# A change to a kernel

A Trainium2 kernel in raw Bass. Each change is traced through the code before it is run; then its result is given, and at the end why.

## The inputs

From the reference program:

~~~python
kernel_name = 'mk_vit_tower_d1_tok_img768_r4_7cfedf'
~~~

The reference program's inputs, by name, type and shape:

~~~text
x: float32 [64, 12, 224, 224]
L0_tok_channel_weights: float32 [12, 192]
L0_attn_w_qkv: float32 [192, 576]
L0_attn_w_proj: float32 [192, 192]
L0_attn_b_proj: float32 [192]
L0_ffn_router_w: float32 [8, 192]
L0_ffn_w1: float32 [8, 192, 768]
L0_ffn_b1: float32 [8, 768]
L0_ffn_w2: float32 [8, 768, 192]
L0_ffn_b2: float32 [8, 192]
~~~

## The kernel

This version passes the check below. Parts that the changes do not touch are left out, as marked.

~~~python
from contextlib import ExitStack
import numpy as np
import concourse.bass as bass
from concourse import mybir
# ... lines 5 to 10 stand in the diff
AX = mybir.AxisListType
B, C, IMG, PATCH = 64, 12, 224, 16
G = IMG // PATCH
NTOK = G * G
E = 192
HEADS, HD = 12, 16
NE, FF = 8, 768
EPS = 1e-5
IPS = 4
STEPS = B // IPS
# ... lines 21 to 27 stand in the diff
HV = HD + 1
NV = HEADS * HV
ATT = E + U
KA = (ATT + 1) // 2
KB = ATT - KA
RES = E + NE
ROW = E + NE + 1
T = 512
# ... lines 36 to 45 stand in the diff
PRO = 4
TILES = 57
TAIL = (TILES - (STEPS - PRO) * TILES_PER_STEP) // TILES_PER_STEP
for _s in range(PRO, STEPS):
    assert 2 * NTOK * IPS * _s - T * (TILES_PER_STEP * (_s - PRO + 1)) > NE * (T - 1)
assert 2 * NTOK * IPS * (PRO - 1) > NE * (T - 1)
# ... lines 52 to 58 stand in the diff
    _W += _w
CONSTS = _W
def constants():
    c = np.zeros((128, CONSTS), np.float32)
    def put(name, a, rows):
        o, w = _C[name]
# ... lines 65 to 75 stand in the diff
    for i in range(U):
        for k in range(i, U):
            f = FOFF[i] + k - i
            first[i, f] = second[k, f] = 1
# ... lines 80 to 91 left out
    put("wvinit", wv, U)
    put("iota", np.tile(np.arange(NE), (128, 1)), 128)
    put("base", np.tile(np.arange(NE) * CAP, (128, 1)), 128)
    t = np.arange(NT)
    put("ids", (t % IPS) * NTOK + (t // IPS) * TOK + np.arange(TOK)[:, None], TOK)
# ... lines 97 to 106 stand in the diff
    b2_d = nc.dram_tensor("b2_d", [NE, 3, E], BF16, kind="Internal").ap()
    with ExitStack() as ctx:
        def sb(name, shape, dt=F32):
            return ctx.enter_context(nc.sbuf_tensor(name, shape, dt))
        def sem(name):
            return ctx.enter_context(nc.semaphore(name))
        ps = ctx.enter_context(nc.psum_tensor("ps", [128, 8, 512], F32))
# ... lines 114 to 124 stand in the diff
        smallr = sb("smallr", [NE, 4])
        resA = sb("resA", [KA, RES])
        resB = sb("resB", [KB, RES])
# ... lines 128 to 134 stand in the diff
        b2f = sb("b2f", [NE, 2, E])
        b2s = sb("b2s", [NE, 3, E], BF16)
        pad = sb("pad", [128, TP, ROW])
# ... lines 138 to 145 stand in the diff
        phi = sb("phi", [TOK, NT, NF])
        gts = sb("gts", [U, IPS, NF])
        phiT = sb("phiT", [NF, NT * TOK])
        gws = sb("gws", [NF, IPS, NV])
        us = sb("us", [NF, HEADS, IPS, HV])
# ... lines 151 to 167 left out
        mask = sb("mask", [TOK, (NT + 1) * NE], BF16)
        ids = sb("ids", [TOK, NT])
        base = sb("base", [128, NE])
# ... lines 171 to 178 left out
        pidx = sb("pidx", [128, NE], U32)
        pick = sb("pick", [128, 8])
        hotE = sb("hotE", [128, 3, NE])
# ... lines 182 to 209 stand in the diff
        def given(engine, name, ins):
            ins.then_inc(s_set[engine], 1)
        def set_wait(eng, engine, name):
            eng.wait_ge(s_set[engine], SETUP[engine].index(name) + 1)
        s_dve = sem("dve_step")
        s_dvs = sem("dve_setup")
        s_dvt = sem("dve_tile")
        s_pooled = sem("pooled")
        s_psum1 = sem("rows_summed")
        s_pT = sem("pT_ready")
        s_mix = sem("mix_ready")
        s_var1, s_rstd1 = sem("var1_ready"), sem("rstd1_ready")
        s_phi = sem("phi_ready")
        s_g, s_phT = sem("moments_ready"), sem("phiT_turned")
        s_gts, s_phTs = sem("moments_copied"), sem("phiT_copied")
        s_gw, s_gws = sem("gw_ready"), sem("gw_copied")
        s_u, s_us = sem("u_ready"), sem("u_copied")
        s_num, s_att = sem("num_ready"), sem("att_ready")
        s_turn, s_tA, s_tB = sem("att_turned"), sem("attT_by_act"), sem("attT_by_dve")
        s_res, s_h1 = sem("residual_ready"), sem("residual_copied")
        s_stored = sem("residual_stored")
        s_var2, s_rstd2 = sem("var2_ready"), sem("rstd2_ready")
        s_gap, s_th = sem("gap_ready"), sem("tanh_ready")
        s_mask, s_rank = sem("mask_ready"), sem("rank_ready")
        s_slots = sem("slots_ready")
        s_listed = sem("rows_listed")
# ... lines 236 to 242 stand in the diff
        s_ends = sem("list_ends_ready")
        NUMB, TURN, RESB = (1, 2, 0, 1), (2, 0, 1, 2), (0, 1, 2, 0)
        HB, XB = (3, 4, 5, 3, 4, 5), (3, 4)
        def yout(n):
            return ps[:, 6 + n // 2, (n % 2) * E:(n % 2 + 1) * E]
# ... lines 248 to 263 stand in the diff
                    elif with_step:
                        if name[0] == "Q":
                            if "Q" in handlers:
                                handlers["Q"](s, int(name[1:]))
                        elif name in handlers:
                            handlers[name](s)
        def schedule(eng, handlers, start=None, prime=None, before_tail=None):
            with eng.Fori(0, PRO) as s:
                if start:
                    start(s)
                tiles_do(eng, handlers, s=s, with_tiles=False)
            if prime:
                prime()
            with eng.Fori(PRO, STEPS - 1) as s:
                if start:
                    start(s)
                tiles_do(eng, handlers, s=s, j=(s - PRO) * TILES_PER_STEP)
            s = STEPS - 1
            tiles_do(eng, handlers, s=s, j=(s - PRO) * TILES_PER_STEP, pooling=False)
            if before_tail:
                before_tail()
            with eng.Fori(0, TAIL) as i:
                tiles_do(eng, handlers, j=i * TILES_PER_STEP + (STEPS - PRO) * TILES_PER_STEP, with_step=False)
        def wait_first(eng, signal, value):
            eng.wait_ge(signal, value)
            eng.sem_inc(s_waits, 1)
        block = ctx.enter_context(nc.Block())
        @block.sync
        def _(sp):
            sp.dma_start(cst[:], consts).then_inc(d_cst, 16)
            def load_chunk(s, k):
                sp.dma_start(xbuf[:, k % XSLOTS],
                             xv[bass.ds(s * IPS + k // 2, 1), :, CH * (k % 2):CH * (k % 2) + CH]
                             .rearrange("b p c w -> p (b c) w")).then_inc(d_x[k % XSLOTS], 16)
            def load_first(s):
# ... lines 299 to 305 stand in the diff
                (b2f[:, 0, :], b2), (padi[:], padids),
            ]
            for dst, src in weights:
# ... lines 309 to 315 stand in the diff
            sp.dma_start(out[TOKENS:TOKENS + T].rearrange("(p n) c -> p n c", n=TP),
                         pad[:, :, 0:E]).then_inc(d_pad, 16)
            set_wait(sp, "dve", "b2")
            sp.dma_start(b2_d, b2s[:]).then_inc(d_b2, 16)
# ... lines 320 to 366 stand in the diff
                tiles_do(sp, handlers, s=s, j=(s - PRO) * TILES_PER_STEP)
            s = STEPS - 1
            listed[0] = s + 1
            tiles_do(sp, handlers, s=s, j=(s - PRO) * TILES_PER_STEP, pooling=False)
            sp.wait_ge(s_ends, 1)
            for e in range(NE):
                end = sp.value_load(endi[0:1, e:e + 1], min_val=e * CAP,
                                    max_val=e * CAP + TOKENS)
                sp.dma_start(rows_d[bass.ds(end, T)].rearrange("(p n) c -> p n c", n=TP), pad[:]).then_inc(d_pad, 16)
            sp.wait_ge(d_pad, 32 + 16 * NE)
            listed[0] = STEPS + 1
            with sp.Fori(0, TAIL) as i:
                tiles_do(sp, handlers, j=i * TILES_PER_STEP + (STEPS - PRO) * TILES_PER_STEP, with_step=False)
            sp.wait_ge(s_free, 3 + TILES)
        @block.gpsimd
        def _(pool):
# ... lines 383 to 389 stand in the diff
            nc.gpsimd.memset(mask[:], 0.0)
            nc.gpsimd.memset(ones[:], 1.0)
            nc.gpsimd.memset(cwT[:, :, 0:1], 0.0)
            given("pool", "fills", nc.gpsimd.memset(nhalf[:], -0.5))
            pool.wait_ge(d_w, 16 * 9)
            set_wait(pool, "pool", "zeros")
            given("pool", "pad", nc.gpsimd.tensor_copy(pad[:, :, ROW - 1:ROW].bitcast(I32), padi[:].unsqueeze(2)))
            def S2(s):
# ... lines 398 to 400 left out
            def set_wait_once(eng):
                set_wait(eng, "pool", "fills")
            def S8(s):
                pool.wait_ge(s_var2, s + 1)
                nc.gpsimd.tensor_tensor(rstd2[:], var2[:], nhalf[:], ALU.pow).then_inc(s_rstd2, 1)
            def Q(s, q):
                if q == 0:
                    wait_first(pool, s_slots, s + 1)
                for t in (2 * q, 2 * q + 1):
                    for k in range(2):
                        pool.indirect_dma_start(
                            rows_d, bass.IndirectOffsetOnAxis(ap=sloti[:, k * NT + t:k * NT + t + 1], axis=0),
# ... lines 413 to 419 stand in the diff
                for n in range(TP):
                    pool.indirect_dma_start(
                        out, bass.IndirectOffsetOnAxis(ap=xr[:, b, n, ROW - 1:ROW].bitcast(I32), axis=0),
                        ys[:, b, n, :], None, compute_op=ALU.add).then_inc(d_add, 16)
                pool.wait_ge(d_add, j * (16 * TP) + 16 * TP)
                pool.sem_inc(s_free, 1)
            schedule(pool, {"S2": S2, "S8": S8, "Q": Q, "A": A})
        @block.scalar
        def _(act):
            copy = nc.scalar.copy
            set_wait(act, "pe", "turned")
            turned = ps[0:KH, 1, 0:4 * KA].rearrange("p (a k) -> p a k", a=4)
            copy(resT[:, 0:2, :], turned[:, 0:2, :])
            given("act", "resT", copy(resT[:, 2:4, 0:KB], turned[:, 2:4, 0:KB]))
            set_wait(act, "pe", "logits")
            copy(resA[:, E:RES], ps[0:KA, 3, 0:NE])
            given("act", "logits", copy(resB[:, E:RES], ps[0:KB, 3, NE:2 * NE]))
            set_wait(act, "pe", "values")
            given("act", "values", copy(wv3[:, :, 0:HD], ps[0:U, 4, 0:E].rearrange("p (h d) -> p h d", h=HEADS)))
# ... lines 439 to 445 stand in the diff
                    set_wait(act, "dve", f"score{h - 2}")
                given("act", f"factors{h}", copy(afac[:, h % 2], factors(h)[:, 1]))
# ... lines 448 to 454 stand in the diff
                act.wait_ge(s_phT, s + 1)
                copy(phiT[:].rearrange("p (a b) -> p a b", a=2), ps[0:NF, 1:3, 0:IPS * TOK]).then_inc(s_phTs, 1)
            def S5(s):
                act.wait_ge(s_u, s + 1)
                hh = HEADS // 2
                w = hh * IPS * HV
                copy(us[:, 0:hh].rearrange("p h i v -> p (h i v)"), ps[0:NF, 2, 0:w])
                copy(us[:, hh:HEADS].rearrange("p h i v -> p (h i v)"), ps[0:NF, 0, 0:w]).then_inc(s_us, 1)
            def S7(s):
# ... lines 464 to 467 left out
            def S8(s):
                act.wait_ge(s_stored, s + 1)
                for q in range(4):
                    act.wait_ge(s_res, s * 4 + q + 1)
                    copy(h1s[:, 2 * q:2 * q + 2, :],
                         ps[0:TOK, RESB[q], 0:2 * RES].rearrange("p (a r) -> p a r", a=2)).then_inc(s_h1, 1)
            def R(s):
                act.wait_ge(s_gap, s + 1)
# ... lines 476 to 486 stand in the diff
                act.wait_ge(s_y, j * TP + n + 1)
                if n == 1:
                    act.wait_ge(s_gate, j + 1)
# ... lines 490 to 497 stand in the diff
            ident = const("ident")
            def turn(dst, src):
                n = src.shape[0]
                return nc.tensor.transpose(dst, src, ident[0:n, 0:n])
            set_wait(pe, "dve", "router")
            for hf in range(2):
                cols = slice(hf * KH, (hf + 1) * KH)
                turn(ps[0:KH, 0, hf * C:(hf + 1) * C], cwc[:, cols])
                turn(ps[0:KH, 0, 64 + hf * NE:64 + (hf + 1) * NE], rts[:, cols])
                turn(ps[0:KH, 1, hf * KA:hf * KA + KA], resA[:, cols])
                last = turn(ps[0:KH, 1, (2 + hf) * KA:(2 + hf) * KA + KB], resB[:, cols])
# ... lines 509 to 519 stand in the diff
                for hf in range(2):
                    last = mm(ps[0:k, 3, r * NE:(r + 1) * NE], resT[:, 2 * r + hf, 0:k], rtT[:, hf, :],
                              start=hf == 0, stop=hf == 1)
            given("pe", "logits", last)
            for hf in range(2):
# ... lines 525 to 533 left out
            set_wait(pe, "act", "qk")
# ... lines 535 to 537 left out
            set_wait(pe, "dve", "amat")
# ... lines 539 to 542 left out
            set_wait(pe, "act", "bmat")
            selg = const("selg", U)
            for h in range(HEADS):
                if h >= 6:
                    set_wait(pe, "dve", f"score{h - 6}")
                for k in range(4):
                    last = mm(ps[0:NF, h % 6, k * NF:(k + 1) * NF], selg[:, k * NF:(k + 1) * NF],
                              bmat[:, h, (k % 2) * NF:(k % 2 + 1) * NF], start=True, stop=True)
# ... lines 551 to 560 stand in the diff
                pe.wait_ge(s_pT, s + 1)
                for hf in range(2):
                    last = mm(ps[0:TOK, 1, hf * 96:(hf + 1) * 96],
                              pT[:, hf * G // 2:(hf + 1) * G // 2, :].rearrange("p i j -> p (i j)"), mix,
                              start=True, stop=True)
                last.then_inc(s_mix, 1)
            def S3(s):
# ... lines 568 to 577 left out
            def S4(s):
# ... lines 579 to 584 left out
            def S5(s):
# ... lines 586 to 592 left out
            def S6(s):
# ... lines 594 to 602 left out
            def S7(s):
# ... lines 604 to 612 left out
            def S8(s):
                for q in range(4):
                    pe.wait_ge(s_tA, s * 2 + (1, 2, 2, 2)[q])
                    pe.wait_ge(s_tB, s * 2 + (1, 1, 2, 2)[q])
                    if q == 3:
                        pe.wait_ge(s_h1, s * 4 + 1)
                    for t in (2 * q, 2 * q + 1):
                        o = ps[0:TOK, RESB[q], (t % 2) * RES:(t % 2 + 1) * RES]
                        mm(o, attA[:, t * TOK:(t + 1) * TOK], resA[:], start=True, stop=False)
                        last = mm(o, attB[:, t * TOK:(t + 1) * TOK], resB[:], start=False, stop=True)
                    last.then_inc(s_res, 1)
# ... lines 624 to 658 stand in the diff
        @block.vector
        def _(dve):
            V = nc.vector
            step_links, tile_links = 21, 10
            pos_ = {"step": 0, "tile": 0}
            def mark(ins, kind="step"):
                pos_[kind] += 1
                return ins.then_inc(s_dve if kind == "step" else s_dvt, 1)
            def own(i, kind="step", alone=False):
                wait = wait_first if alone else type(dve).wait_ge
                if kind == "step":
                    wait(dve, s_dve, i * step_links + pos_["step"])
                else:
# ... lines 672 to 687 stand in the diff
                ins.then_inc(s_dvs, 1)
                dve.wait_ge(s_dvs, n_set[0])
            dve.wait_ge(d_cst, 16)
            V.tensor_copy(base[:], const("base"))
            V.tensor_copy(cons[:], const("base"))
# ... lines 693 to 697 left out
            given("dve", "cwc", V.tensor_scalar(cwc[:], cws[:], small[:, 1:2], None, ALU.add))
            link(V.tensor_reduce(smallr[:, 0:1], rts[:], AX.X, ALU.add))
            link(V.tensor_scalar(smallr[:, 1:2], smallr[:, 0:1], -1.0 / E, None, ALU.mult))
            given("dve", "router", V.tensor_scalar(rts[:], rts[:], smallr[:, 1:2], None, ALU.add))
            set_wait(dve, "pe", "turned")
# ... lines 703 to 721 stand in the diff
                link(V.tensor_tensor(atmp[:], factors(h)[:, 0], afac[:, h % 2], ALU.mult))
                given("dve", f"score{h}", V.tensor_tensor(score[:, h, :], atmp[:, 0], atmp[:, 1], ALU.add))
            set_wait(dve, "dve", f"score{HEADS - 1}")
            given("dve", "score", V.tensor_scalar(score[0:1, :, 0:1], score[0:1, :, 0:1], 0.5, None, ALU.add))
# ... lines 726 to 731 left out
            def S2(s):
# ... lines 733 to 743 left out
                V.tensor_scalar(var1[:], var1[:], EPS, None, ALU.add).then_inc(s_var1, 1)
# ... lines 745 to 751 left out
            def S4(s):
                dve.wait_ge(s_gw, s + 1)
                V.tensor_copy(gws[:].rearrange("p (a b) v -> p a (b v)", a=2), ps[0:NF, 0:2, 0:2 * NV]).then_inc(s_gws, 1)
            def S6(s):
                for q in range(4):
# ... lines 757 to 762 left out
                    V.tensor_tensor(att[:, 2 * q:2 * q + 2, 0:E].rearrange("p a (h d) -> p a h d", h=HEADS),
                                    num[:, :, :, 0:HD], bc(rden[:], HD), ALU.mult).then_inc(s_att, 1)
            def S7(s):
# ... lines 766 to 769 left out
            def S8(s):
                for q in range(4):
                    dve.wait_ge(s_h1, s * 4 + q + 1)
                    for t in (2 * q, 2 * q + 1):
                        V.bn_stats(stats[:, t, :], h1s[:, t, 0:E])
                        last = V.max(top[:, t, :], h1s[:, t, E:RES])
                mark(last)
                own(s, alone=True)
                for t in range(NT):
                    V.bn_aggr(mv[:, t, :], stats[:, t, :])
                    last = V.max_index(topi[:, t, :], top[:, t, :], h1s[:, t, E:RES])
                mark(last)
                own(s, alone=True)
                V.tensor_scalar(var2[:].unsqueeze(2), mv[:, :, 1:2], EPS, None, ALU.add).then_inc(s_var2, 1)
                V.tensor_tensor(gap[:].unsqueeze(2), top[:, :, 0:1], top[:, :, 1:2], ALU.subtract)
                mark(V.tensor_copy(idxf[:].rearrange("p k t -> p t k"), topi[:, :, 0:2]))
                own(s)
                mark(V.tensor_tensor(hot[:], bc(idxf[:].rearrange("p k t -> p (k t)"), NE),
                                     const("iota", TOK).unsqueeze(1).to_broadcast([TOK, 2 * NT, NE]), ALU.is_equal))
                own(s)
                V.tensor_tensor(mask[:, 0:NT * NE].rearrange("p (t e) -> p t e", t=NT), hot[:, 0:NT, :],
                                hot[:, NT:2 * NT, :], ALU.add).then_inc(s_mask, 1)
            def R(s):
                dve.wait_ge(s_rstd2, s + 1)
                V.tensor_tensor(gap[:], gap[:], rstd2[:], ALU.mult).then_inc(s_gap, 1)
# ... lines 795 to 805 left out
                mark(V.tensor_tensor(hotw[:], hot[:], bc(gk[:].rearrange("p k t -> p (k t)"), NE), ALU.mult))
                own(s)
                mark(V.tensor_tensor(rows[:, :, E:E + NE], hotw[:, 0:NT, :], hotw[:, NT:2 * NT, :], ALU.add))
            def S9(s):
# ... lines 810 to 819 stand in the diff
                                     pos[:].unsqueeze(1).to_broadcast([TOK, 2, NT * NE]), ALU.mult))
                own(s)
                mark(V.tensor_reduce(slotf[:], hotw[:], AX.X, ALU.add))
                own(s)
                V.tensor_copy(sloti[:], slotf[:]).then_inc(s_slots, 1)
                assert pos_["step"] == step_links, pos_
            def L(j, b, first=False):
                nb = (b + 1) % 3
# ... lines 828 to 843 left out
                then(V.scalar_tensor_tensor(out=pick[:, 4:5], in0=pick[:, 3:4], scalar=pick[:, 1:2],
                                            in1=pick[:, 2:3], op0=ALU.mult, op1=ALU.add))
                if not first:
                    dve.wait_ge(s_picked, i)
                V.tensor_copy(seli[0:1, 0:1], pick[0:1, 0:1])
# ... lines 849 to 855 stand in the diff
                                     hotE[:, nb].unsqueeze(1).to_broadcast([128, TP, NE]), ALU.mult), "tile")
# ... lines 857 to 870 stand in the diff
        "L0_ffn_w1", "L0_ffn_b1", "L0_ffn_w2", "L0_ffn_b2"]
def kernel(**inputs):
# ... lines 873 to 891 left out
~~~

## The check

Each version is built for the chip and then run in the instruction-level simulator with its race detector on. The run must end, and the outputs must be finite and agree with the reference within bounds. A version can fail by a data race, a semaphore race, a deadlock, NaN or inf, wrong values, a read of memory that it has not written, or a refusal by the build. The simulator fills memory that was never written with NaN and refuses most reads of bytes that still belong to an earlier tile. The race detector takes semaphore waits and drains, with what follows from them, as order. Queue order serves between TensorE's matmuls and transposes, except in the row-tile case below; on another engine it does not order a compute instruction's write after an earlier compute instruction's read, whatever the distance. It also counts as data races, when nothing orders them, two engines on one PSUM bank and 32-partition quadrant, reads included; two matmuls from different row tiles of one tiling mode into one bank and quadrant; and two Pool instructions in which different Q7 cores both read or both write the same 16 partitions, the cores being counted from each operand's start partition. A wait on an engine's compute instruction covers its earlier compute instructions. Most reads of SBUF or PSUM bytes last written under another tensor's name are refused, padding included.

## Change 1, to the kernel above

~~~diff
--- before.py
+++ after.py
@@ -5,6 +5,7 @@
 ALU = mybir.AluOpType
 ACT = mybir.ActivationFunctionType
 F32 = mybir.dt.float32
+F32R = mybir.dt.float32r
 BF16 = mybir.dt.bfloat16
 I32 = mybir.dt.int32
 U32 = mybir.dt.uint32
@@ -21,7 +22,6 @@
 TOK = NTOK // 2
 NT = 2 * IPS
 ROWP = IMG // 2
-CPAD = 32
 U = C + 1
 NF = U * (U + 1) // 2
 FOFF = [sum(U - a for a in range(i)) for i in range(U)]
@@ -36,10 +36,12 @@
 TP = T // 128
 MC = FF // 128
 KH = E // 2
+KB1 = E - 128
 TOKENS = B * NTOK
 CAP = TOKENS + T
 IDLE = NE * CAP
 CHUNKS = 2 * IPS
+PARTS = 2 * CHUNKS
 XSLOTS = 4
 CH = C // 2
 TILES_PER_STEP = 3
@@ -52,7 +54,8 @@
 assert TILES * T > 2 * TOKENS + NE * (T - 1)
 _C = {}
 _W = 0
-for _n, _w in (("ident", 128), ("rowsel", G), ("mixinit", 2 * IPS * C), ("self", 2 * NF), ("selg", 4 * NF),
+for _n, _w in (("ident", 128), ("rowsel", G), ("mixinit", 2 * IPS * C), ("spread", IPS * C), ("block", IPS * C),
+               ("self", 2 * NF), ("selg", 4 * NF),
                ("e00", U), ("half", NF), ("wvinit", NV), ("iota", NE), ("base", NE), ("ids", NT),
                ("tri", 128)):
     _C[_n] = (_W, _w)
@@ -65,11 +68,10 @@
         c[:rows, o:o + w] = np.asarray(a, np.float32).reshape(rows, w)
     put("ident", np.eye(128), 128)
     put("rowsel", np.arange(ROWP)[:, None] // (PATCH // 2) == np.arange(G), ROWP)
-    mix = np.zeros((128, 2 * IPS * C))
-    for i in range(IPS):
-        for k in range(C):
-            mix[CPAD * i + k, C * i + k] = 1
-    put("mixinit", mix, 128)
+    w = IPS * C
+    put("mixinit", np.eye(w, 2 * w), w)
+    put("spread", np.tile(np.eye(C), (1, IPS)), C)
+    put("block", np.kron(np.eye(IPS), np.ones((C, C))), w)
     first = np.zeros((U, NF))
     second = np.zeros((U, NF))
     once = np.ones(NF)
@@ -97,10 +99,12 @@
     put("tri", np.arange(TOK)[:, None] < np.where(np.arange(128) < TOK, np.arange(128), 0), TOK)
     pad = np.arange(TOKENS, TOKENS + T, dtype=np.int32).reshape(128, TP)
     return c, pad
+STEP_ALONE = ("S1 S2 P0 P1 P2 S3 S4 P3 P4 S5 S6 P5 S7 P6 P7 S8 P8 P9 R P10 P11 P12 P13 P14 P15 S9 "
+              "Q0 Q1 Q2 Q3").split()
 ORDER = [
-    "L S1 M0 S2 M1 P0 M2 P1 S3 M3 M4 S4 M5 X S5 N0 N1 S6 N2 P2 N3 A".split(),
-    "L M0 S7 M1 P3 M2 S8 M3 P4 M4 M5 X R N0 P5 N1 N2 N3 A".split(),
-    "L S9 Q0 M0 M1 Q1 V P6 M2 M3 Q2 M4 M5 Q3 X N0 P7 N1 N2 N3 A".split(),
+    "L S1 M0 S2 M1 Z P0 M2 P1 M3 K S3 P2 M4 M5 W X S4 N0 P3 N1 S5 N2 P4 N3 S6 A".split(),
+    "L M0 P5 M1 Z S7 P6 M2 M3 K P7 M4 S8 M5 W X P8 N0 P9 N1 N2 P10 R N3 A".split(),
+    "L S9 Q0 M0 P11 M1 Z P12 M2 Q1 M3 K P13 M4 M5 Q2 W X P14 N0 Q3 N1 P15 N2 N3 A".split(),
 ]
 def vit_layer(nc, x, cw, w_qkv, w_proj, b_proj, router, w1, b1, w2, b2, consts, padids, out):
     rows_d = nc.dram_tensor("rows_d", [IDLE + T, ROW], F32, kind="Internal").ap()
@@ -114,11 +118,11 @@
         cst = sb("cst", [128, CONSTS])
         tri = sb("tri", [TOK, 128], BF16)
         ones = sb("ones", [TOK, 128], BF16)
-        mix = cst[:, _C["mixinit"][0]:_C["mixinit"][0] + 2 * IPS * C]
+        mix = cst[0:IPS * C, _C["mixinit"][0]:_C["mixinit"][0] + 2 * IPS * C]
+        gram = sb("gram", [C, C + IPS * C])
         cws = sb("cws", [C, E])
         cwc = sb("cwc", [C, E])
         cwT = sb("cwT", [KH, 2, U])
-        wqkv = sb("wqkv", [KH, 2, 3 * E])
         rts = sb("rts", [NE, E])
         rtT = sb("rtT", [KH, 2, NE])
         small = sb("small", [C, 4])
@@ -128,7 +132,6 @@
         resT = sb("resT", [KH, 4, KA])
         qk = sb("qk", [HD, 2, HEADS, U])
         amat = sb("amat", [U, HEADS, U])
-        bmat = sb("bmat", [U, HEADS, 2 * NF])
         afac = sb("afac", [NF, 2, 2, NF])
         atmp = sb("atmp", [NF, 2, NF])
         score = sb("score", [NF, HEADS, NF])
@@ -138,8 +141,8 @@
         padi = sb("padi", [128, TP], I32)
         nhalf = sb("nhalf", [TOK, NT])
         xbuf = sb("xbuf", [ROWP, XSLOTS, CH, 2 * IMG])
-        red = sb("red", [ROWP, IPS, CPAD, G])
-        pT = sb("pT", [128, G, G])
+        red = sb("red", [ROWP, IPS, C, G])
+        pT = sb("pT", [IPS * C, G, G])
         prod = sb("prod", [TOK, NT, C])
         var1 = sb("var1", [TOK, NT])
         rstd1 = sb("rstd1", [TOK, NT])
@@ -182,28 +185,39 @@
         tmpE = sb("tmpE", [128, NE])
         seli = sb("seli", [1, 2], I32)
         xr = sb("xr", [128, 3, TP, ROW])
-        w1s = sb("w1s", [KH, 3, 2, FF])
-        w2s = sb("w2s", [128, 3, MC, E])
+        w1r = sb("w1r", [128, 2, FF])
+        w1h = sb("w1h", [128, 2, FF], F32R)
+        w1l = sb("w1l", [128, 2, FF], F32R)
+        w2r = sb("w2r", [128, MC, E])
+        w2h = sb("w2h", [128, MC, E], F32R)
+        w2l = sb("w2l", [128, MC, E], F32R)
         b1s = sb("b1s", [128, 3, MC])
         b2t = sb("b2t", [3, 3, E], BF16)
-        xT = sb("xT", [KH, 2, T])
-        hT = sb("hT", [128, MC, T])
+        xh = sb("xh", [128, T], F32R)
+        xl = sb("xl", [128, T], F32R)
+        xb = sb("xb", [128, T], F32R)
+        hf = sb("hf", [128, 2, T])
+        hh = sb("hh", [128, MC, T], F32R)
+        hl = sb("hl", [128, MC, T], F32R)
         gmul = sb("gmul", [128, TP, NE])
         gate = sb("gate", [128, 3, TP])
         ys = sb("ys", [128, 3, TP, E])
+        bmat = ys[0:U].rearrange("p a n e -> p (a n e)")[:, 0:HEADS * 2 * NF].rearrange("p (h f) -> p h f", h=HEADS)
+        wqkv = w1r[0:KH].rearrange("p a f -> p (a f)")[:, 0:2 * 3 * E].rearrange("p (a f) -> p a f", a=2)
         def const(name, rows=128):
             o, w = _C[name]
             return cst[0:rows, o:o + w]
         d_cst, d_w, d_b2, d_pad = sem("d_cst"), sem("d_w"), sem("d_b2"), sem("d_pad")
         d_x = [sem(f"d_x{i}") for i in range(XSLOTS)]
         d_h1, d_scat, d_add = sem("d_h1"), sem("d_scat"), sem("d_add")
-        d_tile = [sem(f"d_tile{i}") for i in range(3)]
+        d_rows = [sem(f"d_rows{i}") for i in range(3)]
+        d_w1, d_w2 = sem("d_w1"), sem("d_w2")
         SETUP = {
             "pool": ["zeros", "fills", "pad"],
-            "dve": ["copies", "cwc", "router", "cwT", "rtT", "mix", "amat"]
+            "dve": ["copies", "cwc", "router", "cwT", "rtT", "gram", "wide", "mix", "amat"]
                    + [f"score{h}" for h in range(HEADS)] + ["score", "b2"],
             "act": ["resT", "logits", "values", "qk", "bmat"] + [f"factors{h}" for h in range(HEADS)],
-            "pe": ["turned", "gram", "logits", "values", "qk", "amat", "bmat"]
+            "pe": ["turned", "gram", "wide", "blocks", "logits", "values", "qk", "amat", "bmat"]
                   + [f"factors{h}" for h in range(HEADS)],
         }
         s_set = {e: sem(f"set_{e}") for e in SETUP}
@@ -236,7 +250,9 @@
         s_pick, s_picked = sem("tile_picked"), sem("pick_read")
         s_free = sem("tile_buffers_free")
         s_xt, s_xa, s_xd = sem("rows_turned"), sem("xT_by_act"), sem("xT_by_dve")
-        s_h, s_hT = sem("hidden_ready"), sem("hidden_gelu")
+        s_w1h, s_w1l = sem("w1_high_ready"), sem("w1_low_ready")
+        s_w2h, s_w2l = sem("w2_high_ready"), sem("w2_low_ready")
+        s_h, s_hT, s_hl = sem("hidden_ready"), sem("hidden_gelu"), sem("hidden_low_ready")
         s_y, s_ys = sem("y_ready"), sem("y_scaled")
         s_gate = sem("gate_ready")
         s_waits = sem("waits_passed")
@@ -248,16 +264,16 @@
         def factors(h):
             return ps[0:NF, h % 6, 0:4 * NF].rearrange("p (a b f) -> p b a f", a=2, b=2)
         def tile_landed(j, buf):
-            return (j - buf) * 32 + 96
+            return (j - buf) * 16 + 48
         wv3 = const("wvinit", U).rearrange("p (h v) -> p h v", h=HEADS)
         xv = x.rearrange("b c (p r) w -> b p c (r w)", r=2)
         outv = out[0:TOKENS].rearrange("(b h p) e -> b p h e", h=2, p=TOK)
         def tiles_do(eng, handlers, s=None, j=None, with_tiles=True, with_step=True, pooling=True):
-            for b, names in enumerate(ORDER):
+            for b, names in enumerate(ORDER if with_tiles else [STEP_ALONE]):
                 for name in names:
-                    if name in ("L", "X", "A") or name[0] in "MN":
+                    if name[0] in "LZKMWXNA":
                         if with_tiles and name[0] in handlers:
-                            handlers[name[0]](j + b, b, *[int(n) for n in name[1:]])
+                            handlers[name[0]](j + b, b, *([int(name[1:])] if name[1:] else []))
                     elif name[0] == "P":
                         if with_step and pooling and "P" in handlers:
                             handlers["P"](s, int(name[1:]))
@@ -299,7 +315,7 @@
                 for k in range(XSLOTS):
                     load_chunk(s, k)
             weights = [
-                (cws[:], cw), (wqkv[:], w_qkv.rearrange("(h p) f -> p h f", p=KH)), (rts[:], router),
+                (cws[:], cw), (wqkv, w_qkv.rearrange("(h p) f -> p h f", p=KH)), (rts[:], router),
                 (resA[:, 0:E], w_proj[0:KA]), (resB[0:E - KA, 0:E], w_proj[KA:E]),
                 (resB[E - KA:E - KA + C, 0:E], cw),
                 (resB[E - KA + C:KB, 0:E], b_proj.rearrange("(a e) -> a e", a=1)),
@@ -309,7 +325,7 @@
                 sp.dma_start(dst, src).then_inc(d_w, 16)
             load_first(0)
             for k in range(XSLOTS, CHUNKS):
-                sp.wait_ge(s_pooled, k - XSLOTS + 1)
+                sp.wait_ge(s_pooled, 2 * (k - XSLOTS) + 2)
                 load_chunk(0, k)
             set_wait(sp, "pool", "pad")
             sp.dma_start(rows_d[IDLE:IDLE + T].rearrange("(p n) c -> p n c", n=TP), pad[:]).then_inc(d_pad, 16)
@@ -320,47 +336,50 @@
             sp.wait_ge(d_b2, 16)
             sp.wait_ge(d_pad, 32)
             def start(s):
-                sp.wait_ge(s_pooled, s * CHUNKS + CHUNKS)
+                sp.wait_ge(s_pooled, s * PARTS + PARTS)
                 load_first(s + 1)
-            def P(s, k):
-                if k < XSLOTS:
-                    sp.wait_ge(s_pooled, s * CHUNKS + CHUNKS + k + 1)
-                    load_chunk(s + 1, k + XSLOTS)
-            def load_tile(j, buf, listed):
+            def P(s, p):
+                if p % 2 and p // 2 < XSLOTS:
+                    sp.wait_ge(s_pooled, s * PARTS + PARTS + p + 1)
+                    load_chunk(s + 1, p // 2 + XSLOTS)
+            def load_tile(j, buf, listed, first=False):
                 wait_first(sp, s_pick, j + 1)
                 e = sp.value_load(seli[0:1, 0:1], min_val=0, max_val=NE - 1)
                 row = sp.value_load(seli[0:1, 1:2], min_val=0, max_val=IDLE)
                 sp.sem_inc(s_picked, 1)
+                if not first:
+                    sp.wait_ge(s_w1l, j)
+                for dst, src in ((w1r[:, 0], w1[bass.ds(e, 1), 0:128]), (w1r[0:KB1, 1], w1[bass.ds(e, 1), 128:E]),
+                                 (w1r[KB1:128, 1], w1[bass.ds(e, 1), 128:E])):
+                    sp.dma_start(dst, src.rearrange("b p f -> p (b f)")).then_inc(d_w1, 16)
                 sp.wait_ge(s_free, j + 1)
                 sp.wait_ge(s_listed, listed)
-                w = d_tile[buf]
+                w = d_rows[buf]
                 sp.dma_start(xr[:, buf], rows_d[bass.ds(row, T)]
                              .rearrange("(p n) c -> p n c", n=TP)).then_inc(w, 16)
-                for hf in range(2):
-                    sp.dma_start(w1s[:, buf, hf], w1[bass.ds(e, 1), hf * KH:(hf + 1) * KH]
-                                 .rearrange("b p f -> p (b f)")).then_inc(w, 16)
-                sp.dma_start(w2s[:, buf], w2[bass.ds(e, 1)]
-                             .rearrange("b (m p) f -> p (b m) f", p=128)).then_inc(w, 16)
                 sp.dma_start(b1s[:, buf], b1[bass.ds(e, 1)]
                              .rearrange("b p m -> p (b m)")).then_inc(w, 16)
                 sp.dma_start(b2t[:, buf], b2_d[bass.ds(e, 1)]
                              .rearrange("b k c -> k (b c)")).then_inc(w, 16)
-            listed = [None]
+                return e
+            def load_w2(e):
+                sp.dma_start(w2r[:], w2[bass.ds(e, 1)].rearrange("b (m p) f -> p (b m) f", p=128)).then_inc(d_w2, 16)
+            listed, expert = [None], [None]
             def L(j, b):
-                load_tile(j + 1, (b + 1) % 3, listed[0])
-            def S9(s):
+                expert[0] = load_tile(j + 1, (b + 1) % 3, listed[0])
+            def K(j, b):
+                sp.wait_ge(s_w2l, j + 1)
+                load_w2(expert[0])
+            def S8(s):
                 sp.wait_ge(s_h1, s * IPS + IPS)
                 for hf in range(2):
                     sp.dma_start(outv[bass.ds(s * IPS, IPS), :, hf].rearrange("b p e -> p b e"),
                                  h1s[:, hf * IPS:(hf + 1) * IPS, 0:E]).then_inc(d_h1, 16)
-            def V(s):
-                sp.wait_ge(d_h1, s * 32 + 32)
-                sp.sem_inc(s_stored, 1)
-            handlers = {"P": P, "L": L, "S9": S9, "V": V}
+            handlers = {"P": P, "L": L, "K": K, "S8": S8}
             with sp.Fori(0, PRO) as s:
                 start(s)
                 tiles_do(sp, handlers, s=s, with_tiles=False)
-            load_tile(0, 0, PRO + 1)
+            load_w2(load_tile(0, 0, PRO + 1, first=True))
             with sp.Fori(PRO, STEPS - 1) as s:
                 start(s)
                 listed[0] = s + 1
@@ -383,7 +402,6 @@
             pool.sem_inc(s_stored, 1)
             pool.sem_inc(s_listed, 1)
             pool.sem_inc(s_free, 3)
-            nc.gpsimd.memset(red[:], 0.0)
             given("pool", "zeros", nc.gpsimd.memset(pad[:], 0.0))
             nc.gpsimd.memset(phi[:, :, 0:1], 1.0)
             nc.gpsimd.memset(att[:, :, ATT - 1:ATT], 1.0)
@@ -413,7 +431,8 @@
                             rows[:, t, :], None).then_inc(d_scat, 16)
                 if q == 3:
                     pool.wait_ge(d_scat, s * (32 * NT) + 32 * NT)
-                    pool.wait_ge(s_stored, s + 2)
+                    pool.wait_ge(d_h1, s * 32 + 32)
+                    pool.sem_inc(s_stored, 1)
                     pool.sem_inc(s_listed, 1)
             def A(j, b):
                 wait_first(pool, s_ys, j * TP + TP)
@@ -439,7 +458,7 @@
             set_wait(act, "pe", "qk")
             given("act", "qk", copy(qk[:].rearrange("p a h u -> p (a h u)"), ps[0:HD, 5, 0:2 * HEADS * U]))
             set_wait(act, "pe", "bmat")
-            given("act", "bmat", copy(bmat[:].rearrange("p (a b) f -> p a (b f)", b=2), ps[0:U, 0:6, 0:4 * NF]))
+            given("act", "bmat", copy(bmat.rearrange("p (a b) f -> p a (b f)", b=2), ps[0:U, 0:6, 0:4 * NF]))
             for h in range(HEADS):
                 set_wait(act, "pe", f"factors{h}")
                 if h >= 2:
@@ -448,7 +467,7 @@
             def S1(s):
                 act.wait_ge(s_psum1, s + 1)
                 copy(pT[:].rearrange("p i j -> p j i"),
-                     ps[:, 0, 0:NTOK].rearrange("p (j i) -> p j i", j=G)).then_inc(s_pT, 1)
+                     ps[0:IPS * C, 0, 0:NTOK].rearrange("p (j i) -> p j i", j=G)).then_inc(s_pT, 1)
             def S3(s):
                 act.wait_ge(s_g, s + 1)
                 copy(gts[:].rearrange("p i f -> p (i f)"), ps[0:U, 0, 0:IPS * NF]).then_inc(s_gts, 1)
@@ -476,11 +495,24 @@
                 nc.scalar.activation(th[:], gap[:], ACT.Tanh, scale=0.5).then_inc(s_th, 1)
             def M(j, b, m):
                 act.wait_ge(s_h, j * MC + m + 1)
-                nc.scalar.activation(hT[:, m, :], ps[:, HB[m], :], ACT.Gelu,
-                                     bias=b1s[:, b, m:m + 1]).then_inc(s_hT, 1)
+                if m >= 2:
+                    act.wait_ge(s_hl, j * MC + m - 1)
+                for dst in (hh[:, m, :], hf[:, m % 2, :]):
+                    last = nc.scalar.activation(dst, ps[:, HB[m], :], ACT.Gelu, bias=b1s[:, b, m:m + 1])
+                last.then_inc(s_hT, 1)
+            def W(j, b, first=False):
+                if not first:
+                    act.wait_ge(s_h, j * MC + MC)
+                act.wait_ge(d_w1, j * 48 + 96)
+                copy(w1h[:].rearrange("p a f -> p (a f)"), w1r[:].rearrange("p a f -> p (a f)")).then_inc(s_w1h, 1)
+            def Z(j, b):
+                act.wait_ge(d_w2, j * 16 + 16)
+                copy(w2h[:].rearrange("p a f -> p (a f)"), w2r[:].rearrange("p a f -> p (a f)")).then_inc(s_w2h, 1)
             def X(j, b):
                 act.wait_ge(s_xt, j * 2 + 3)
-                copy(xT[:, 0, :], ps[0:KH, XB[0], :]).then_inc(s_xa, 1)
+                copy(xh[:], ps[:, XB[0], :]).then_inc(s_xa, 1)
+                act.wait_ge(s_xt, j * 2 + 4)
+                copy(xb[KB1:128], ps[KB1:128, XB[1], :]).then_inc(s_xa, 1)
             def N(j, b, n):
                 if n % 2 == 0:
                     return
@@ -490,8 +522,11 @@
                 for i in (n - 1, n):
                     nc.scalar.activation(ys[:, b, i, :], yout(i), ACT.Copy,
                                          scale=gate[:, b, i:i + 1]).then_inc(s_ys, 1)
-            schedule(act, {"S1": S1, "S3": S3, "S5": S5, "S7": S7, "S8": S8, "R": R, "M": M, "X": X, "N": N},
-                     prime=lambda: X(-1, -1))
+            def prime():
+                W(-1, -1, first=True)
+                X(-1, -1)
+            schedule(act, {"S1": S1, "S3": S3, "S5": S5, "S7": S7, "S8": S8, "R": R, "M": M, "W": W, "Z": Z,
+                           "X": X, "N": N}, prime=prime)
         @block.tensor
         def _(pe):
             mm = nc.tensor.matmul
@@ -509,11 +544,15 @@
             given("pe", "turned", last)
             set_wait(pe, "pool", "fills")
             set_wait(pe, "dve", "cwT")
-            for i in range(IPS):
-                for hf in range(2):
-                    last = mm(ps[CPAD * i:CPAD * i + C, 2, 0:C], cwT[:, hf, 1:U], cwT[:, hf, 1:U],
-                              start=hf == 0, stop=hf == 1)
+            for hf in range(2):
+                last = mm(ps[0:C, 2, 0:C], cwT[:, hf, 1:U], cwT[:, hf, 1:U], start=hf == 0, stop=hf == 1)
             given("pe", "gram", last)
+            set_wait(pe, "dve", "gram")
+            given("pe", "wide", mm(ps[0:C, 2, 64:64 + IPS * C], gram[:, 0:C], const("spread", C),
+                                   start=True, stop=True))
+            set_wait(pe, "dve", "wide")
+            given("pe", "blocks", mm(ps[0:IPS * C, 2, 128:128 + IPS * C], const("spread", C), gram[:, C:C + IPS * C],
+                                     start=True, stop=True))
             set_wait(pe, "dve", "rtT")
             set_wait(pe, "act", "resT")
             for r, k in ((0, KA), (1, KB)):
@@ -551,10 +590,10 @@
                 given("pe", f"factors{h}", last)
             set_wait(pe, "dve", "b2")
             def S1(s):
-                pe.wait_ge(s_pooled, s * CHUNKS + CHUNKS)
+                pe.wait_ge(s_pooled, s * PARTS + PARTS)
                 lhs = red[:].rearrange("p i c j -> p (i c) j")
                 for jj in range(G):
-                    last = mm(ps[:, 0, jj * G:(jj + 1) * G], lhs[:, :, jj], const("rowsel", ROWP),
+                    last = mm(ps[0:IPS * C, 0, jj * G:(jj + 1) * G], lhs[:, :, jj], const("rowsel", ROWP),
                               start=True, stop=True)
                 last.then_inc(s_psum1, 1)
             def S2(s):
@@ -624,35 +663,40 @@
             def S9(s):
                 pe.wait_ge(s_mask, s + 1)
                 w = (NT + 1) * NE
-                mm(ps[:, 1, 0:w], tri[:], mask[:], start=True, stop=False)
+                mm(ps[:, 2, 0:w], tri[:], mask[:], start=True, stop=False)
                 for k in range(1, NT + 1):
-                    last = mm(ps[:, 1, k * NE:w], ones[:], mask[:, 0:w - k * NE], start=False, stop=k == NT)
+                    last = mm(ps[:, 2, k * NE:w], ones[:], mask[:, 0:w - k * NE], start=False, stop=k == NT)
                 last.then_inc(s_rank, 1)
             def M(j, b, m):
                 if m == 0:
-                    pe.wait_ge(d_tile[b], tile_landed(j, b))
-                    pe.wait_ge(s_xa, j + 1)
-                    pe.wait_ge(s_xd, j + 1)
+                    pe.wait_ge(s_w1l, j + 1)
+                    pe.wait_ge(s_xd, j * 2 + 2)
                 elif m >= 3:
                     pe.wait_ge(s_hT, j * MC + m - 2)
-                for hf in range(2):
-                    last = mm(ps[:, HB[m], :], w1s[:, b, hf, m * 128:(m + 1) * 128], xT[:, hf, :],
-                              start=hf == 0, stop=hf == 1)
+                cols = slice(m * 128, (m + 1) * 128)
+                parts = [(w1h[:, 0, cols], xh[:]), (w1h[:, 0, cols], xl[:]), (w1l[:, 0, cols], xh[:]),
+                         (w1h[:, 1, cols], xb[:]), (w1l[KB1:128, 1, cols], xb[KB1:128])]
+                for i, (w, r) in enumerate(parts):
+                    last = mm(ps[:, HB[m], :], w, r, start=i == 0, stop=i == len(parts) - 1)
                 last.then_inc(s_h, 1)
             def X(j, b, first=False):
                 nb = (b + 1) % 3
-                pe.wait_ge(d_tile[nb], tile_landed(j + 1, nb))
+                pe.wait_ge(d_rows[nb], tile_landed(j + 1, nb))
                 for hf in range(2):
                     if not first:
                         pe.wait_ge(s_hT, j * MC + 4 + hf)
                     for n in range(TP):
-                        last = turn(ps[0:KH, XB[hf], n * 128:(n + 1) * 128], xr[:, nb, n, hf * KH:(hf + 1) * KH])
+                        last = turn(ps[:, XB[hf], n * 128:(n + 1) * 128], xr[:, nb, n, hf * KB1:hf * KB1 + 128])
                     last.then_inc(s_xt, 1)
             def N(j, b, n):
                 if n == 0:
-                    pe.wait_ge(s_hT, j * MC + MC)
+                    pe.wait_ge(s_hl, j * MC + MC)
+                    pe.wait_ge(s_w2l, j + 1)
+                cols = slice(n * 128, (n + 1) * 128)
                 for m in range(MC):
-                    mm(yout(n), hT[:, m, n * 128:(n + 1) * 128], w2s[:, b, m, :], start=m == 0, stop=False)
+                    mm(yout(n), hh[:, m, cols], w2h[:, m, :], start=m == 0, stop=False)
+                    mm(yout(n), hh[:, m, cols], w2l[:, m, :], start=False, stop=False)
+                    mm(yout(n), hl[:, m, cols], w2h[:, m, :], start=False, stop=False)
                 mm(yout(n), ones[0:3, :], b2t[:, b, :], start=False, stop=True).then_inc(s_y, 1)
             schedule(pe, {"S1": S1, "S2": S2, "S3": S3, "S4": S4, "S5": S5, "S6": S6, "S7": S7, "S8": S8,
                           "S9": S9, "M": M, "X": X, "N": N}, prime=lambda: X(-1, -1, first=True))
@@ -672,16 +716,14 @@
                     wait(dve, s_dvt, i * tile_links + pos_["tile"])
             def bc(ap, n):
                 return ap.unsqueeze(len(ap.shape)).to_broadcast(list(ap.shape) + [n])
-            def P(s, k):
-                s1 = s + 1
-                dve.wait_ge(d_x[k % XSLOTS], s1 * (16 * CHUNKS // XSLOTS) + 16 * (k // XSLOTS) + 16)
-                n = CH // 2
-                for c in (0, n):
-                    o = CH * (k % 2) + c
-                    last = V.tensor_reduce(red[:, k // 2, o:o + n, :],
-                                           xbuf[:, k % XSLOTS, c:c + n, :]
-                                           .rearrange("p c (r j w) -> p c j r w", r=2, j=G), AX.XY, ALU.add)
-                last.then_inc(s_pooled, 1)
+            def P(s, p):
+                k, c = p // 2, (p % 2) * (CH // 2)
+                if c == 0:
+                    dve.wait_ge(d_x[k % XSLOTS], (s + 1) * (16 * CHUNKS // XSLOTS) + 16 * (k // XSLOTS) + 16)
+                o = CH * (k % 2) + c
+                V.tensor_reduce(red[:, k // 2, o:o + CH // 2, :],
+                                xbuf[:, k % XSLOTS, c:c + CH // 2, :]
+                                .rearrange("p c (r j w) -> p c j r w", r=2, j=G), AX.XY, ALU.add).then_inc(s_pooled, 1)
             n_set = [0]
             def link(ins):
                 n_set[0] += 1
@@ -703,19 +745,20 @@
             given("dve", "cwT", V.tensor_copy(cwT[:, :, 1:U], ps[0:KH, 0, 0:2 * C].rearrange("p (a c) -> p a c", a=2)))
             given("dve", "rtT", V.tensor_copy(rtT[:], ps[0:KH, 0, 64:64 + 2 * NE].rearrange("p (a c) -> p a c", a=2)))
             set_wait(dve, "pe", "gram")
-            for i in range(IPS):
-                o = IPS * C + i * C
-                last = V.tensor_scalar(mix[CPAD * i:CPAD * i + C, o:o + C], ps[CPAD * i:CPAD * i + C, 2, 0:C],
-                                       1.0 / E, None, ALU.mult)
-            given("dve", "mix", last)
+            given("dve", "gram", V.tensor_scalar(gram[:, 0:C], ps[0:C, 2, 0:C], 1.0 / E, None, ALU.mult))
+            set_wait(dve, "pe", "wide")
+            given("dve", "wide", V.tensor_copy(gram[:, C:C + IPS * C], ps[0:C, 2, 64:64 + IPS * C]))
+            set_wait(dve, "pe", "blocks")
+            given("dve", "mix", V.tensor_tensor(mix[:, IPS * C:2 * IPS * C], ps[0:IPS * C, 2, 128:128 + IPS * C],
+                                                const("block", IPS * C), ALU.mult))
             set_wait(dve, "pe", "amat")
             given("dve", "amat", V.scalar_tensor_tensor(
                 out=amat[:], in0=ps[0:U, 6, 0:HEADS * U].rearrange("p (h u) -> p h u", h=HEADS), scalar=HD ** -0.5,
                 in1=const("e00", U).unsqueeze(1).to_broadcast([U, HEADS, U]), op0=ALU.mult, op1=ALU.add))
             set_wait(dve, "pool", "fills")
             for h in range(HEADS):
-                if h < CHUNKS:
-                    P(-1, h)
+                for p in range(4 * h // 3, 4 * (h + 1) // 3):
+                    P(-1, p)
                 set_wait(dve, "act", f"factors{h}")
                 if h:
                     set_wait(dve, "dve", f"score{h - 1}")
@@ -810,10 +853,10 @@
                 dve.wait_ge(s_rank, s + 1)
                 own(s)
                 mark(V.tensor_tensor(pos[:].rearrange("p (t e) -> p t e", t=NT),
-                                ps[0:TOK, 1, 0:NT * NE].rearrange("p (t e) -> p t e", t=NT),
+                                ps[0:TOK, 2, 0:NT * NE].rearrange("p (t e) -> p t e", t=NT),
                                 base[0:TOK].unsqueeze(1).to_broadcast([TOK, NT, NE]), ALU.add))
                 own(s)
-                mark(V.tensor_tensor(base[:], ps[:, 1, NT * NE:(NT + 1) * NE], base[:], ALU.add))
+                mark(V.tensor_tensor(base[:], ps[:, 2, NT * NE:(NT + 1) * NE], base[:], ALU.add))
                 own(s)
                 mark(V.tensor_tensor(hotw[:].rearrange("p (k t) e -> p k (t e)", k=2),
                                      hot[:].rearrange("p (k t) e -> p k (t e)", k=2),
@@ -849,7 +892,7 @@
                 V.tensor_copy(seli[0:1, 1:2], pick[0:1, 4:5]).then_inc(s_pick, 1)
             def X(j, b, first=False):
                 nb = (b + 1) % 3
-                dve.wait_ge(d_tile[nb], tile_landed(j + 1, nb))
+                dve.wait_ge(d_rows[nb], tile_landed(j + 1, nb))
                 if not first:
                     dve.wait_ge(s_gate, j + 1)
                 mark(V.tensor_tensor(gmul[:], xr[:, nb, :, E:E + NE],
@@ -857,14 +900,30 @@
                 own(j + 1, "tile")
                 V.tensor_reduce(gate[:, nb], gmul[:], AX.X, ALU.add).then_inc(s_gate, 1)
                 assert pos_["tile"] == tile_links, pos_
-                dve.wait_ge(s_xt, j * 2 + 4)
-                V.tensor_copy(xT[:, 1, :], ps[0:KH, XB[1], :]).then_inc(s_xd, 1)
+                dve.wait_ge(s_xa, j * 2 + 3)
+                V.tensor_tensor(xl[:], ps[:, XB[0], :], xh[:].bitcast(F32), ALU.subtract).then_inc(s_xd, 1)
+                dve.wait_ge(s_xa, j * 2 + 4)
+                V.tensor_tensor(xb[0:KB1], ps[KB1:128, XB[1], :], xb[KB1:128].bitcast(F32),
+                                ALU.subtract).then_inc(s_xd, 1)
+            def M(j, b, m):
+                dve.wait_ge(s_hT, j * MC + m + 1)
+                V.tensor_tensor(hl[:, m, :], hf[:, m % 2, :], hh[:, m, :].bitcast(F32), ALU.subtract).then_inc(s_hl, 1)
+            def W(j, b):
+                dve.wait_ge(s_w1h, j + 2)
+                V.tensor_tensor(w1l[:, 0], w1r[:, 0], w1h[:, 0].bitcast(F32), ALU.subtract)
+                V.tensor_tensor(w1l[KB1:128, 1], w1r[KB1:128, 1], w1h[KB1:128, 1].bitcast(F32),
+                                ALU.subtract).then_inc(s_w1l, 1)
+            def Z(j, b):
+                dve.wait_ge(s_w2h, j + 1)
+                V.tensor_tensor(w2l[:], w2r[:], w2h[:].bitcast(F32), ALU.subtract).then_inc(s_w2l, 1)
             def prime():
                 L(-1, -1, first=True)
+                W(-1, -1)
                 X(-1, -1, first=True)
             def list_ends():
                 V.tensor_copy(endi[:], base[0:1, :]).then_inc(s_ends, 1)
-            schedule(dve, {"P": P, "S2": S2, "S4": S4, "S6": S6, "S7": S7, "S8": S8, "R": R, "S9": S9, "L": L, "X": X},
+            schedule(dve, {"P": P, "S2": S2, "S4": S4, "S6": S6, "S7": S7, "S8": S8, "R": R, "S9": S9, "L": L, "M": M,
+                           "W": W, "Z": Z, "X": X},
                      prime=prime, before_tail=list_ends)
     return nc
 _INS = ["x", "L0_tok_channel_weights", "L0_attn_w_qkv", "L0_attn_w_proj", "L0_attn_b_proj", "L0_ffn_router_w",
~~~

### Trace

1. Hunks in diff order.
- F32R is added; CPAD goes. New constants are KB1 = 64 and PARTS = 16.
- "mixinit" shrinks to 48 rows; "spread" and "block" are added, so `cst` grows by 96 columns.
- ORDER is rewritten with Z, K and W, and V goes. STEP_ALONE is added.
- `gram` is added. `wqkv` and `bmat` become views of `w1r` and `ys`. `red` and `pT` shrink to 12 channels and 48 rows.
- Single-buffered raw, high and low weights w1 and w2 appear, with `xh`, `xl`, `xb`, `hf`, `hh`, `hl`.
- d_tile becomes `d_rows`, `d_w1`, `d_w2`. New semaphores are s_w1h, s_w1l, s_w2h, s_w2l, s_hl.
- SP: chunk counts are halved into parts, load_tile is split, K is new, S8 stores h1s.
- Pool: the `red` memset goes; Q3 waits on d_h1 and raises s_stored.
- ACT, PE, DVE: hi/lo split handlers M, W, Z, X, N; rank moves from bank 1 to bank 2; P is split in two.

2. Space. Removed: w1s 18432, w2s 13824, xT 4096, hT 12288, bmat 8736, wqkv 4608, red 7168, together 69152 bytes. Added: w1 trio 18432, w2 trio 13824, x trio 6144, hf 4096, hh and hl 24576, red 2688, gram 240, cst 384, together 70384. Growth is 1232 bytes per partition. Allocations are partly left out, so the total cannot be formed; the growth is small.

3. Do the views fit? bmat needs 12*182 = 2184 of 3*4*192 = 2304 elements. wqkv needs 1152 of 1536. Both keep the name of their parent tensor. The first w1r tile load waits s_pick >= 1, which DVE raises in prime after four steps, long after PE read wqkv. ys is first written by ACT N after s_y, on a PE instruction later than every read of bmat. Closed.

4. Setup Gram. `gram[:, 0:C]` is G/E, [12,12]. "wide" gives G^T times spread, [12,48]. "blocks" gives spread^T times wide, [48,48], with entry ((i,c),(j,k)) = G[c,k]. Multiplying by kron(eye(4), ones) leaves the block diagonal, and `mixinit` holds eye in the first 48 columns. pT row order (i c) matches. Bank 2 alternates PE and DVE through given/set_wait: gram, gram, wide, wide, blocks, mix. SETUP lists match code order on both engines. bmat writes bank 2 only after "amat", which DVE issues after "mix". Closed.

5. Is `red` wholly written without the memset? P covers k//2 = 0..3 and channels 6*(k%2)+{0,3}, width 3: all 12. In setup h = 0..11 the ranges are 0..1, 1..2, 2..4 and so on, ending at 16, so all parts 0..15 run. s_pooled reaches 16, as S1(0) expects. SP setup loads chunk 4 at s_pooled >= 2, after both halves of slot 0. In the loop, SP P(s,1) loads chunk 4 at +2; DVE needs it at part 8. Closed.

6. STEP_ALONE puts P15 before S9, so PE S1(s+1) may run before DVE reads rank. S1 writes bank 0 and S2 bank 1; rank is now in bank 2. Bank 2 is next written for the phi turn or later; its PE lines are left out, but the turned data is phi, which DVE writes in S2(s+1) after S9(s). Rank's PE write follows s_mask, which follows all four s_h1, so ACT has left bank 2.

7. Tile weight counts. Tile 0: three w1 DMAs bring d_w1 to 48, and W(-1) waits -48+96 = 48. Tile 1: load_tile(1) waits s_w1l >= 1, and W(0) waits 96. Tile 57: W(56) waits 2784 = 58*48. Each wait is for everything issued. d_w2: Z(0) waits 16, K(0) waits s_w2l >= 1 and then loads tile 1, and Z(1) waits 32. d_rows: tile 3 in slot 0 waits 3*16+48 = 96 = two loads of 48. The last w2 load, for tile 57, is awaited by nobody, but nothing reads or rewrites w2r after it.

8. Can W overwrite w1h while PE reads it? `act.wait_ge(s_h, j * MC + MC)` waits for all six M groups. DVE writes w1l after s_w1h, hence after that too. Z(j) has no explicit wait for N(j-1), but ACT N3(j-1) waited s_y >= j*4 earlier in its own stream. w2l follows through s_w2h. DVE's own reads of w1h and w2h ended before PE could start, since PE waits s_w1l and s_w2l. Closed.

9. hf has two slots. m >= 2 waits s_hl >= j*6+m-1, the count after m-2. For m = 0 and 1 of the next tile, ACT has passed s_y of the last N, and PE N waited s_hl >= j*6+6. The same chain guards hh and hl. The names hf and hh are shadowed only inside PE or local functions in the printed lines; ACT block level does not rebind hf. DVE block level has left-out lines, which are not guessed at.

10. X at j = -1: s_xt 1, ACT writes xh, s_xa 1, DVE writes xl; s_xt 2, ACT writes xb[64:128], s_xa 2, DVE writes xb[0:64]. ACT on bank 4 beside DVE on bank 3 is no collision. M(0,0) waits s_xd >= 2. Bank 5 for M2 was read by ACT M5, which precedes ACT X, which precedes s_xd. xh is overwritten only after s_xt, on a PE instruction later than M5. Closed.

11. Values. The second turn takes columns 64..191, so PSUM partitions 64..127 are rows 128..191. w1r[:,1] holds w1 rows 128..191 twice. `w1h[:, 1]` with `xb` gives Wh*xlow + Wh*xhigh, and w1l[64:128] adds Wl*xhigh. w1l[0:64,1] is never written and never read. N sums hh*w2h, hh*w2l, hl*w2h and the bias. Only low times low is dropped.

12. Operands. The shifted DVE subtraction has one PSUM and one SBUF input, both starting at 64, and 64 partitions. W and Z have two SBUF inputs with equal starts, so the Trainium skill's hang condition for VectorE (two SBUF inputs in different quadrants) does not arise. All F32R matmul operands are written as F32R by ACT or DVE. Does K = 64 at partition 64 clash with another row tile? The other matmuls of its group use K = 128, another mode; the K = 48 mix matmuls go to bank 1, not 3..5. The Trainium skill names no float32r bar on a 64-row tile.

13. b1s and b2t lost their explicit wait in M: PE X(j-1) waited d_rows, and s_h follows it. Their refill waits s_free.

14. Deadlock. Body order M3, K, M5, W, X, N fits: K needs Z, N0 needs M5 and Z, and X needs hT of M3 and M4. L(j) needs s_w1l j+1 from W(j-1). Pool Q3 needs d_h1, issued by SP S8 a body earlier. ACT S8(s) needs s_stored s+1, from Q3(s-1). For load_tile(0), listed 5 = 1 + 4 steps. No cycle appears.

15. d_h1: the next pair of stores is issued only after ACT passes s_stored, which Pool raises after the full count. h1s is likewise free, since Q0 waited s_slots. s_stored now has one incrementing engine.

16. No fault was found. The riskiest access is Z's overwrite of w2h, closed by ACT's earlier `act.wait_ge(s_y, j * TP + n + 1)`. What remains is build acceptance of the F32R half-height matmul and the left-out lines. The forecast is a pass.

Verdict before the run: it passes the check (chance of passing: 80 in 100).

### Result

The version failed with a semaphore race.

~~~text
SemaphoreRace: The program ends on core 0 but no engine of the core is ordered after these semaphore increments. Wait for each on core 0 before the program ends (a plain Pool drain also waits for Pool's own DMAs):
  semaphore $115 d_w2: SP (I-920) (incremented it to 928)
~~~

## Trying a fix

Step 7 names the unawaited `d_w2` load. The first load and 57 runs of `K` give 58 × 16 = 928, while `Z(56)` waits only for 912. SP, which issues them all, must wait for 928 before it ends, since no engine is ordered after that increment.

~~~diff
--- before.py
+++ after.py
@@ -398,4 +398,5 @@
                 tiles_do(sp, handlers, j=i * TILES_PER_STEP + (STEPS - PRO) * TILES_PER_STEP, with_step=False)
             sp.wait_ge(s_free, 3 + TILES)
+            sp.wait_ge(d_w2, 16 * (TILES + 1))
         @block.gpsimd
         def _(pool):
~~~

The added wait is for 16 * 58 = 928, exactly the full count, so it orders SP after the last load and cannot ask for more than is issued. No buffer or other order changes. The last `d_w1` and `d_rows` counts are already awaited by `W(56)` and `X(56)`. The remaining risk is a second fault, such as wrong values, that the check at the program's end hid; nothing printed points to one. Chance of passing: 88 in 100.

The patched version passed the check.

The pass bears out the `d_w2` cause: with SP's wait for 928 the race is gone, and no second fault shows. The patched version was not run on a chip. The patch cures the fault and gives up no part of the change; only the end of SP's program now waits for the surplus transfer. The text before the patch says that SP must wait, which is stricter than the message: it asks only that some engine of the core be ordered after the increment. The same wait on ACT, after its `schedule` call, would also order the last load (not run).

## Why change 1 failed

The deciding rule comes from the message: some engine must be ordered after every DMA's increment before the program ends. SP's closing `sp.wait_ge(s_free, 3 + TILES)` follows Pool's last `A`, not the last w2 transfer. In the first kernel the surplus tile load was awaited by `X`, through `d_tile[nb]`.

Nothing reads the last `w2r`. Whether a late increment does harm on a chip is unsettled (not run).

The trace in hindsight. Step 7 held the whole fault and closed it wrongly: "The last w2 load, for tile 57, is awaited by nobody, but nothing reads or rewrites w2r after it." It tested only the data hazard and assumed that an unread transfer needs no wait. The stated check also fails a version for a semaphore race, and there it matters whether some engine is ordered after the increment, not whether the bytes are used.

The printed code showed the contrast. `W(56)` waits for all of `d_w1`, and `X(56)` for the last load on `d_rows`, while `Z(56)` stops one load short of the end. Step 16 then wrote "No fault was found" and dropped the unawaited load. The patched version leaves the surplus load in place and only waits for it.

To carry over. When a change splits one DMA semaphore into several, or moves a prefetch away from its consumer, compare the final count of each new semaphore with the highest value that any engine waits for. A surplus prefetch whose data nobody reads still needs some engine to be ordered after its increment before the program ends.
